# A change to a kernel

A Trainium2 kernel in raw Bass. Each change is traced through the code before it is run; then its result is given, and at the end why.

## The inputs

From the reference program:

~~~python
kernel_name = 'mk_macaron_d1_jaxref_r4_edfe48'
_drawn_inputs = setup_inputs
def setup_inputs(seed: int=0):
    np.random.seed(seed)
    _w = jnp.asarray
    def _L0_attn_setup():
        import jax, jax.numpy as jnp
        import numpy as np
        B, T, D = (2, 512, 256)
        H = 16
        HD = D // H
        WINDOW = 128
        N_GLOBAL = 1
        SCALE = 1.0 / np.sqrt(HD)
        def _attend_mask(T):
            idx = jnp.arange(T)
            dist = jnp.abs(idx[:, None] - idx[None, :])
            attend = dist <= WINDOW
            glb = idx < N_GLOBAL
            attend = attend | glb[:, None] | glb[None, :]
            return attend
        key = jax.random.key(seed)
        ks = jax.random.split(key, 5)
        scale_w = 1.0 / np.sqrt(D)
        return {'x': jax.random.normal(ks[0], (B, T, D), dtype=jnp.float32), 'Wq': jax.random.normal(ks[1], (D, D), dtype=jnp.float32) * scale_w, 'Wk': jax.random.normal(ks[2], (D, D), dtype=jnp.float32) * scale_w, 'Wv': jax.random.normal(ks[3], (D, D), dtype=jnp.float32) * scale_w, 'Wo': jax.random.normal(ks[4], (D, D), dtype=jnp.float32) * scale_w}
    _L0_attn_in = _L0_attn_setup()
    def _L0_ffn_setup():
        import jax, jax.numpy as jnp
        import numpy as np
        CAPACITY_FACTOR = 1.25
        key = jax.random.key(seed)
        ks = jax.random.split(key, 6)
        B, S, H, E = (4, 1024, 256, 8)
        scale = 1.0 / np.sqrt(H)
        return {'tokens': jax.random.normal(ks[0], (B, S, H), dtype=jnp.float32), 'gate_w': jax.random.normal(ks[1], (E, H), dtype=jnp.float32) * scale, 'w1': jax.random.normal(ks[2], (E, H, H), dtype=jnp.float32) * scale, 'b1': jax.random.normal(ks[3], (E, H), dtype=jnp.float32) * 0.01, 'w2': jax.random.normal(ks[4], (E, H, H), dtype=jnp.float32) * scale, 'b2': jax.random.normal(ks[5], (E, H), dtype=jnp.float32) * 0.01}
    _L0_ffn_in = _L0_ffn_setup()
    _d = {'L0_attn_x': _L0_attn_in['x'], 'L0_attn_Wq': _L0_attn_in['Wq'], 'L0_attn_Wk': _L0_attn_in['Wk'], 'L0_attn_Wv': _L0_attn_in['Wv'], 'L0_attn_Wo': _L0_attn_in['Wo'], 'L0_ffn_gate_w': _L0_ffn_in['gate_w'], 'L0_ffn_w1': _L0_ffn_in['w1'], 'L0_ffn_b1': _L0_ffn_in['b1'], 'L0_ffn_w2': _L0_ffn_in['w2'], 'L0_ffn_b2': _L0_ffn_in['b2']}
    _x0 = _d['L0_attn_x']
    _d['L0_attn_x'] = jax.random.normal(jax.random.fold_in(jax.random.key(seed), 1), (4, 2048, 256), dtype=_x0.dtype)
    del _x0
    return _d
def setup_inputs(seed=0):
    import zlib
    import numpy as np
    out = dict(_drawn_inputs(seed))
    spreads = {}
    factors = {}
    for name, (base, spread) in spreads.items():
        noise = np.random.default_rng([zlib.crc32(name.encode()), seed]).standard_normal(out[name].shape)
        drawn = base * np.exp(spread * noise) if base else spread * noise
        out[name] = jnp.asarray(drawn.astype(out[name].dtype))
    for name, factor in factors.items():
        out[name] = (out[name] * factor).astype(out[name].dtype)
    return out
~~~

## The kernel

This version passes the check below. Parts that the changes do not touch are left out, as marked.

~~~python
import concourse.bass as bass
from concourse import mybir
from contextlib import ExitStack
FP32 = mybir.dt.float32
BF16 = mybir.dt.bfloat16
I32 = mybir.dt.int32
ALU = mybir.AluOpType
ACT = mybir.ActivationFunctionType
AX = mybir.AxisListType
B, T, D = 4, 2048, 256
H, HD = 16, 16
E = 8
# ... lines 13 to 17 left out
P = 128
NT = T // P
KC = D // P
HG = 4
NG = H // HG
SP = 32
VW = HD + 1
WIN = 2 * WINDOW + SP
# ... lines 26 to 29 left out
C_IDENT = 0
# ... lines 31 to 36 left out
def build(nc, x, wqk, wback, wv, wo, gate, w1, b1, w2, b2, consts, x1, out):
    ctx = ExitStack()
    with ctx:
        def sb(name, shape, dt=FP32):
            return ctx.enter_context(nc.sbuf_tensor(name, shape, dt))
# ... lines 42 to 48 stand in the diff
        xn = sb("xn", [P, 4, D])
        wo_turned = sb("wo_turned", [P, KC, D])
        gate_fold = sb("gate_fold", [P, KC, E])
        gate_sum = sb("gate_sum", [P, E])
# ... lines 53 to 63 left out
        wv_sb = sb("wv_sb", [P, KC, D])
        wo_sb = sb("wo_sb", [P, KC, D])
        gate_sb = sb("gate_sb", [P, KC, E])
        con = sb("con", [P, C_END])
# ... lines 68 to 74 stand in the diff
        s0T = sb("s0T", [P, NT, H])
        row_max = sb("row_max", [P, 2, HG, NT])
        p0_arg = sb("p0_arg", [P, NT, HG])
        p0 = sb("p0", [P, 2, NT, HG])
# ... lines 79 to 105 left out
        ident = con[:, C_IDENT:C_IDENT + P]
        band = [con[:, C_BAND + i * WIN:C_BAND + (i + 1) * WIN] for i in range(3)]
        pick = con[:, C_PICK:C_PICK + NG * SP].rearrange("p (g c) -> p g c", g=NG)
        diag = con[:, C_DIAG:C_DIAG + H * VW]
        rank = con[:, C_RANK:C_RANK + E]
        v_heads = v_sb[:, :, 0:H * VW].rearrange("p t (h c) -> p t h c", c=VW)
# ... lines 112 to 118 stand in the diff
                 "peak_ready", "peak0_ready", "sg_ready", "pg_ready", "pg_pads",
# ... lines 120 to 126 stand in the diff
        sems = {n: ctx.enter_context(nc.semaphore(n)) for n in names}
        nums = [s.num for s in sems.values()]
        assert max(nums) - min(nums) + 1 == len(nums)
        S = sems
# ... lines 131 to 228 left out
        def experts(src, dst, flags):
# ... lines 230 to 239 left out
            with nc.Fori(0, N // 512) as c:
                norm_tokens(load=lambda sp: sp.dma_start(x_ring[0][:, :, :], chunk_of(src, c))
                            .then_inc(S["x_ring0"], 16))
                with nc.Fori(0, E) as e:
                    kept = nc.values_load(flags[0:1, bass.ds(e, 1)], min_val=0, max_val=1)
                    with nc.If(kept != 0):
                        with nc.Block() as block:
                            @block.sync
                            def _(sp):
                                for to, frm in ((w1_sb, w1[bass.ds(e, 1)].rearrange("o p k n -> p (o k) n")),
# ... lines 250 to 252 left out
                                    sp.dma_start(to, frm).then_inc(S["setup_in"], 16)
# ... lines 254 to 281 left out
                            def _(dve):
                                dve.wait_ge(S["pool_step"], 1)
                                for t in range(4):
                                    dve.wait_ge(S["pe_step"], KC + t + 1)
                                    dve.scalar_tensor_tensor(out=x_ring[0][:, t, :], in0=banks[2 + t][:, 0:D],
                                                             scalar=weight[:, t:t + 1], in1=x_ring[0][:, t, :],
                                                             op0=ALU.mult, op1=ALU.add)
                        reset()
                with nc.Block() as block:
                    @block.sync
                    def _(sp):
                        sp.dma_start(chunk_of(dst, c), x_ring[0][:, :, :]).then_inc(S["stored"], 16)
# ... lines 294 to 310 stand in the diff
            opens, begins, ends = {}, {}, {}
            def opening(step, quarter, *event):
                opens.setdefault(4 * step + quarter, []).append(event)
            def begin(step, quarter, *event):
                begins.setdefault(4 * step + quarter, []).append(event)
            def end(step, quarter, *event):
                ends.setdefault(4 * step + quarter, []).append(event)
            def norm(i, step):
                for t in range(4):
                    opening(step + 3, t, "NORM", i, t)
                for p in range(2):
                    begin(step + 4, 3, "XT", i, p)
                    opening(step + 5, 0, "XT_IN", i, p)
                begin(step + 7, 2, "GATE", i)
                opening(step + 7, 3, "GATE_IN", i)
            order = []
# ... lines 327 to 333 stand in the diff
                if phase == "EARLY":
                    end(step - 4 if b else -24, 0, "LOAD", i)
                else:
                    late = step - 4
                    end(late - 1, 0, "LOAD", i)
                    for p in range(2):
                        begin(late, 1, "TURN_ATTN", i, p)
# ... lines 341 to 353 left out
            for n in range(NG * nb):
                for c in range(4):
# ... lines 356 to 360 left out
                    opening(t, done, "PIECE1", n, c)
                    end(t, done, "REST", n, c)
                    opening(t, done + 2, "PIECE2", n, c)
                    end(t, done + 2, "PIECE3", n, c)
                    end(t + 5, 3, "STACK", n, c)
                end(NT * n + NT - 1, 3, "KEY0", n)
                begin(NT * n + NT, 0, "TURN_MAX", n)
# ... lines 368 to 375 stand in the diff
                    for part in range(4):
                        if u < 7:
                            begin(r + 10 + 2 * u, part, "VALUES", b, u, part)
                        else:
                            begin(r + 23, 1 + part // 2, "VALUES", b, u, part)
                    if u < 7:
                        opening(r + 11 + 2 * u, 0, "VALUES_IN", b, u)
# ... lines 383 to 385 left out
                for stage, t in enumerate((-5, -1, 3, 7, 11, 15, 23, 27, 31) if b else (1, 3, 5, 7, 9, 11, 23, 27, 31)):
                    for part in range(FIRST_PARTS[stage]):
                        begin(r + t, 3 + part // 2, "FIRST", b, stage, part)
                    late = (FIRST_PARTS[stage] + 1) // 2
# ... lines 390 to 392 left out
            if first:
# ... lines 394 to 396 left out
                for half in range(2):
                    begin(2 + 4 * half, 3, "FOLD", half)
                    opening(3 + 4 * half, 0, "FOLD_IN", half)
                last = max(max(opens), max(ends)) // 4 + 1
                for part, at in enumerate((NT * NG * nb + 1, last)):
                    for op in range(ROUTE_OPS[part]):
                        end(at, 4 * op + 3 if part == 0 else op, "ROUTE", part, op)
                end(last, ROUTE_OPS[1], "COUNT")
            return order, opens, begins, ends
# ... lines 406 to 415 stand in the diff
            steps = range(min(ends) // 4, max(max(opens), max(ends)) // 4 + 1)
            events = []
            for k in steps:
                pv, b = k - LAG_PV, k - LAG_B
                for h in range(HG):
# ... lines 421 to 437 stand in the diff
            for now, event in enumerate(events):
                kind = event[0]
                if kind in FILLS:
                    key = event[:-1] if kind in PARTED else event
                    if key not in place:
                        free = [i for i in range(2) if emptied[i] is not None]
# ... lines 444 to 453 left out
        def attend(nb, dram, batch_at, tiles_at, first):
            order, events, place = schedule(nb, first)
# ... lines 456 to 465 left out
            def bank_of(*key):
                return misc[place[key][0]]
            def filled(*key):
                m, n = place[key]
                return S[f"misc_full{m}"], n + 1
            def emptied(*key):
                m, n = place[key]
                return S[f"misc_free{m}"], n + 1
            def claim(pe, *key):
                m, n = place[key]
                if n:
                    pe.wait_ge(S[f"misc_free{m}"], n)
            def full_sem(*key):
                return S[f"misc_full{place[key][0]}"]
            def free_sem(*key):
                return S[f"misc_free{place[key][0]}"]
# ... lines 482 to 501 left out
            def route_view(part):
                first_tile, end_tile = ROUTE_TILES[part]
# ... lines 504 to 513 left out
            with nc.Block() as block:
                @block.sync
                def _(sp):
# ... lines 517 to 530 left out
                    for kind, *n in events:
# ... lines 532 to 553 left out
                        elif kind == "STACK":
# ... lines 555 to 560 left out
                            for piece, ready in enumerate(("piece1_ready", "piece2_ready", "piece3_ready")):
                                sp.wait_ge(S[ready], i + 1)
                                for t in range(TERMS):
                                    at = slice(HD * t, HD * (t + 1))
# ... lines 565 to 586 left out
                def _(pe):
# ... lines 588 to 591 left out
                    for kind, *n in events:
# ... lines 593 to 600 left out
                            last.then_inc(full_sem("XT", i, p), 1)
                        elif kind == "GATE":
# ... lines 603 to 611 left out
                            for t in range(4):
                                for k in range(KC):
                                    for s in range(4):
                                        at = P * t + SP * s
# ... lines 616 to 621 left out
                            last.then_inc(full_sem("GATE", i), 1)
# ... lines 623 to 642 left out
                            last.then_inc(full_sem("FOLD", half), 1)
# ... lines 644 to 655 left out
                            last.then_inc(full_sem("TURN_ATTN", i, p), 1)
# ... lines 657 to 670 left out
                                last.then_inc(full_sem("PROJECT", i, p), 1)
                        elif kind == "QK":
                            g, c, part = n
                            half, k = divmod(part, KC)
                            if part == 0:
                                if g == 0 and c == 0 and first:
                                    pe.wait_ge(S["wqk_ready"], 1)
                                pe.wait_ge(*emptied("XT", early_index[g // NG, c], 1))
                                claim(pe, "QK", g, c)
                            for s in range(4):
                                at = 512 * c + 256 * half
# ... lines 682 to 685 left out
                            if part == 3:
                                last.then_inc(full_sem("QK", g, c), 1)
                        elif kind == "VALUES":
                            b, u, part = n
                            t, k = divmod(part, KC)
                            if part == 0:
                                pe.wait_ge(*emptied("XT", early_index[b, u // 2], 1))
                                claim(pe, "VALUES", b, u)
                            for s in range(4):
                                at = (2 * u + t) * P + SP * s
# ... lines 696 to 698 left out
                            if part == 3:
                                last.then_inc(full_sem("VALUES", b, u), 1)
                        elif kind == "FIRST":
                            b, stage, part = n
                            m = bank_of("FIRST", b, stage)
                            if stage == 0:
                                pe.wait_ge(*emptied("XT", early_index[b, 0], 1))
                                claim(pe, "FIRST", b, stage)
                                for g in range(NG):
                                    for k in range(KC):
                                        for s in range(4):
                                            at = slice(SP * s, SP * (s + 1))
                                            last = pe.matmul(m[at, g:g + 1], wqk_sb[:, g, k, at], xnT[:, k, 0:1],
                                                             start=(k == 0), stop=(k == KC - 1))
                            elif stage == 1:
                                pe.wait_ge(*emptied("FIRST", b, 0))
                                pe.wait_ge(S["wback_in"], 32 * (b + 1))
                                claim(pe, "FIRST", b, stage)
                                for k in range(KC):
                                    for g in range(NG):
                                        for s in range(4):
                                            at = k * P + SP * s
# ... lines 721 to 723 left out
                            elif stage == 2:
                                half, k = divmod(part, KC)
                                if part == 0:
                                    pe.wait_ge(*emptied("FIRST", b, 1))
                                    pe.wait_ge(*emptied("XT", early_index[b, 3], 1))
                                    claim(pe, "FIRST", b, stage)
                                for g in range(4):
                                    at = 512 * g + 256 * half
# ... lines 732 to 734 left out
                            elif stage == 3:
                                pe.wait_ge(*emptied("FIRST", b, 2))
# ... lines 737 to 740 left out
                            elif stage == 4:
                                pe.wait_ge(S["peak_ready"], b + 1)
                                claim(pe, "FIRST", b, stage)
                                last = pe.transpose(m[0:1, 0:P], small[:, 0:1], ident)
                            elif stage == 5:
                                pe.wait_ge(*emptied("FIRST", b, 4))
                                claim(pe, "FIRST", b, stage)
                                last = pe.matmul(m[:, 0:H], ones[0:1, :], small[0:1, 32:32 + H],
# ... lines 749 to 755 stand in the diff
                            elif stage == 7:
                                if part == 0:
                                    pe.wait_ge(S["pg_ready"], b + 1)
                                    pe.wait_ge(S["pg_pads"], b + 1)
                                    pe.wait_ge(*emptied("VALUES", b, NT // 2 - 1))
                                    claim(pe, "FIRST", b, stage)
# ... lines 762 to 765 left out
                            elif stage == 8:
                                pe.wait_ge(*emptied("FIRST", b, 7))
# ... lines 768 to 770 left out
                            if part == FIRST_PARTS[stage] - 1:
                                last.then_inc(full_sem("FIRST", b, stage), 1)
# ... lines 773 to 788 left out
                        elif kind == "TURN_MAX":
# ... lines 790 to 792 left out
                            pe.transpose(bank_of("TURN_MAX", g)[0:NT * HG, 0:P],
                                         row_max[:, g % 2, :, :].rearrange("p h t -> p (h t)"), ident)\
                              .then_inc(full_sem("TURN_MAX", g), 1)
                        elif kind == "B":
# ... lines 797 to 804 left out
                            if i >= len(b_ring):
                                pe.wait_ge(S["exp_ready"], i - len(b_ring) + 1)
                            for s in range(4):
                                start, final = max(c0, SP * s), min(c1, SP * s + WIN)
                                last = pe.matmul(
                                    b_ring[i % len(b_ring)][SP * s:SP * (s + 1), start:final],
                                    k_stack[g % 2][0:SROWS, h, WINDOW + P * j + SP * s:WINDOW + P * j + SP * (s + 1)],
                                    q_stack[g % 2][0:SROWS, h, P * (j - 1) + start:P * (j - 1) + final],
# ... lines 813 to 834 stand in the diff
                            pe.wait_ge(S["route_step"], sum(ROUTE_OPS))
                            for i, (array, more) in enumerate(((0, False), (1, True), (2, False))):
                                to = b_ring[0][0:1, 0:E] if array == 0 else b_ring[0][0:1, E:2 * E]
# ... lines 838 to 851 stand in the diff
                        act.wait_ge(S["pads_ready"], 1)
                    for kind, *n in events:
                        if kind == "NORM":
                            i, t = n
                            if t == 0:
                                act.wait_ge(S["shift_ready"], i + 1)
                                if early_count[i]:
                                    act.wait_ge(*filled("XT", early[early_count[i] - 1], 1))
# ... lines 860 to 862 left out
                        elif kind == "FOLD_IN":
                            half, = n
                            act.wait_ge(*filled("FOLD", half))
                            if half == 0:
                                act.activation(wo_turned[:, :, :],
                                               bank_of("FOLD", 0)[:, :].rearrange("p (k n) -> p k n", k=KC), ACT.Copy)\
                                   .then_inc(free_sem("FOLD", 0), 1)
                            else:
                                act.activation(gate_sum[:, :], bank_of("FOLD", 1)[:, E * KC:E * (KC + 1)], ACT.Copy)\
                                   .then_inc(S["fold_ready"], 1)
                                act.activation(gate_fold[:, :, :], bank_of("FOLD", 1)[:, 0:E * KC]
                                               .rearrange("p (k e) -> p k e", k=KC), ACT.Copy)\
                                   .then_inc(free_sem("FOLD", 1), 1)
                        elif kind == "XT_IN":
                            i, p = n
                            act.wait_ge(*filled("XT", i, p))
                            act.activation(turned(i)[:, :, 2 * P * p:2 * P * (p + 1)],
                                           bank_of("XT", i, p)[:, :].rearrange("p (k n) -> p k n", k=KC),
                                           ACT.Copy).then_inc(free_sem("XT", i, p), 1)
                        elif kind == "TURN_ATTN_IN":
                            i, p = n
                            _, _, b, c = order[i]
                            if c == 0 and p == 0:
                                act.wait_ge(S["peak_ready"], min(b + 2, nb))
                            act.wait_ge(*filled("TURN_ATTN", i, p))
                            act.activation(attnT[:, p, :, :],
                                           bank_of("TURN_ATTN", i, p)[:, :].rearrange("p (k n) -> p k n", k=KC),
                                           ACT.Copy).then_inc(free_sem("TURN_ATTN", i, p), 1)
                        elif kind == "PIECE1":
# ... lines 892 to 895 left out
                            act.wait_ge(*filled("QK", g, c))
                            act.activation(pieces[i % 2][:, 0, :], bank_of("QK", g, c)[:, :], ACT.Copy)\
                               .then_inc(S["piece1_ready"], 1)
                        elif kind == "PIECE2":
                            g, c = n
                            i = 4 * g + c
                            act.wait_ge(*emptied("QK", g, c))
                            act.activation(pieces[i % 2][:, 1, :], rest[:, :], ACT.Copy)\
                               .then_inc(S["piece2_ready"], 1)
                        elif kind == "VALUES_IN":
                            b, u = n
                            act.wait_ge(*filled("VALUES", b, u))
                            act.activation(v_heads[:, 2 * u:2 * u + 2, :, 0:HD],
                                           bank_of("VALUES", b, u)[:, :].rearrange("p (t h c) -> p t h c", t=2, c=HD),
                                           ACT.Copy).then_inc(free_sem("VALUES", b, u), 1)
                        elif kind == "FIRST_OUT":
                            b, stage = n
                            act.wait_ge(*filled("FIRST", b, 2))
                            act.activation(strip_rows, bank_of("FIRST", b, 2)[:, :], ACT.Copy)\
                               .then_inc(free_sem("FIRST", b, 2), 1)
                        elif kind == "FIRST_IN" and n[1] == 5:
                            b, stage = n
                            act.wait_ge(*emptied("FIRST", b, 5))
                            act.activation(pgT[:, :, 0:H], sg_arg, ACT.Exp, scale=LOGIT_SCALE)\
                               .then_inc(S["pg_ready"], 1)
                        elif kind == "EXP0":
                            g, = n
                            act.wait_ge(S["p0_arg_ready"], g + 1)
                            if g >= 2:
                                act.wait_ge(S["glob_ready"], 4 * (g - 1))
                            act.activation(p0[:, g % 2, :, :], p0_arg[:, :, :], ACT.Exp,
                                           scale=LOGIT_SCALE).then_inc(S["p0_ready"], 1)
                        elif kind == "B":
# ... lines 929 to 936 stand in the diff
                                           ACT.Exp, scale=LOGIT_SCALE).then_inc(S["exp_ready"], 1)
                        elif kind == "K_ONES":
                            h, = n
                            act.activation(k_stack[1][KROWS:SROWS, h, :].rearrange("p (a b) -> p a b", b=P),
                                           ones[KROWS:SROWS, :].unsqueeze(1)
                                           .to_broadcast([SROWS - KROWS, (T + 2 * WINDOW) // P, P]),
                                           ACT.Copy).then_inc(S["k_ones1"], 1)
                        elif kind == "ROUTE" and n[1] == 1:
                            part, _ = n
# ... lines 946 to 964 stand in the diff
                            _, phase, b, c = order[i]
                            tiles = slice(4 * c, 4 * c + 4)
                            pool.wait_ge(S["moments_ready"], 4 * i + 4)
                            if i:
# ... lines 969 to 986 left out
                            else:
                                late = i - early_count[i]
                                pool.tensor_tensor(mean_move[:, :], mean_var[:, i % 2, :, 0], neg_mean[:, b % 2, tiles],
                                                   ALU.add).then_inc(S["move_ready"], 1)
# ... lines 991 to 995 left out
                                pool.wait_ge(S["moved"], 2 * late + 1)
                                pool.wait_ge(*emptied("GATE", i))
                                pool.tensor_tensor(late_move[:, :, :], late_raw[:, late_at(i), :, :], late_move[:, :, :],
                                                   ALU.subtract).then_inc(S["moved"], 1)
                                pool.wait_ge(S["moved"], 2 * late + 2)
# ... lines 1001 to 1004 left out
                        elif kind == "BASE":
                            i, = n
                            _, _, b, c = order[i]
                            pool.wait_ge(*emptied("GATE", early_index[b, c]))
                            pool.wait_ge(S["shift_ready"], early_index[b, c] + 1)
                            late = i - early_count[i]
                            if late == 0 and first:
                                pool.wait_ge(S["fold_ready"], 1)
                            if late >= 2:
                                pool.wait_ge(*emptied("GATE", late_index[divmod(late - 2, 4)]))
# ... lines 1015 to 1023 left out
                        elif kind == "FIRST" and n[1] == 2 and n[2] == 0:
                            b, stage, part = n
                            pool.wait_ge(*filled("FIRST", b, 1))
                            pool.memset(pgT[:, :, H:SP], 0.0).then_inc(S["pg_pads"], 1)
                        elif kind == "CUT":
                            n, = n
                            g, j = divmod(n, NT)
                            pool.wait_ge(S["exp_ready"], HG * (n + 1))
                            if j > 0:
                                part = probs[:, j % 4, :, 0:P]
                                pool.affine_select(out=part, in_=part, compare_op=ALU.is_ge, fill=0.0,
                                                   base=0, pattern=[[0, HG], [1, P]],
                                                   channel_multiplier=-1).then_inc(S["band_ready"], 1)
                            if j < NT - 1:
                                part = probs[:, j % 4, :, 2 * P:3 * P]
                                pool.affine_select(out=part, in_=part, compare_op=ALU.is_ge, fill=0.0,
                                                   base=0, pattern=[[0, HG], [-1, P]],
                                                   channel_multiplier=1).then_inc(S["band_ready"], 1)
                        elif kind == "GLOB":
# ... lines 1043 to 1049 left out
                            at = VW * HG * (g % NG)
# ... lines 1051 to 1057 left out
                def _(dve):
# ... lines 1059 to 1067 left out
                    for kind, *n in events:
# ... lines 1069 to 1082 left out
                        elif kind == "ROUTE":
# ... lines 1084 to 1118 left out
                            else:
                                at = slice(0, 64) if part == 0 and op == 17 else slice(64, 112) if part == 0 else slice(0, 16)
# ... lines 1121 to 1138 left out
                        elif kind == "GATE_IN":
# ... lines 1140 to 1145 left out
                                   .then_inc(free_sem("GATE", i), 1)
                            else:
                                late = i - early_count[i]
# ... lines 1149 to 1153 left out
                                   .then_inc(free_sem("GATE", i), 1)
# ... lines 1155 to 1161 left out
                               .then_inc(free_sem("PROJECT", i, p), 1)
# ... lines 1163 to 1168 left out
                            dve.tensor_tensor(rest[:, :], bank_of("QK", g, c)[:, :], pieces[i % 2][:, 0, :],
                                              ALU.subtract).then_inc(free_sem("QK", g, c), 1)
                        elif kind == "FIRST_IN":
                            b, stage = n
                            m = bank_of("FIRST", b, stage)
                            done = free_sem("FIRST", b, stage)
# ... lines 1175 to 1184 left out
                            elif stage == 2:
                                dve.wait_ge(*emptied("FIRST", b, 2))
                                dve.tensor_reduce(small[:, 0:1], strip_rows, AX.X, ALU.max)\
                                   .then_inc(S["peak_ready"], 1)
                            elif stage == 3:
                                turned_rows = m[:, :].rearrange("p (c g e) -> p g c e", c=4, g=4)
                                dve.tensor_copy(s0T[:, :, :].rearrange("p (g c) h -> p g c h", g=4),
                                                turned_rows[:, :, :, H:2 * H]).then_inc(S["s0_ready"], 1)
# ... lines 1193 to 1198 left out
                            elif stage == 5:
                                dve.wait_ge(*emptied("FIRST", b, 3))
                                dve.tensor_tensor(sg_arg, sg_arg, m[:, 0:H].unsqueeze(1).to_broadcast([P, NT, H]),
                                                  ALU.subtract).then_inc(done, 1)
                            elif stage == 6:
                                if b:
                                    dve.wait_ge(S["glob_ready"], 4 * NG * b)
                                dve.tensor_copy(v0_all[:, :], m[:, 0:H * VW]).then_inc(done, 1)
                            elif stage == 7:
                                dve.tensor_tensor(masked_o0, m[:, 0:H * VW], diag, ALU.mult).then_inc(done, 1)
                            elif stage == 8:
                                dve.tensor_copy(o0_row, m[0:1, 0:H * VW]).then_inc(done, 1)
                                dve.wait_ge(*emptied("FIRST", b, 8))
                                heads = o0_row.rearrange("p (h c) -> p h c", c=VW)
                                dve.reciprocal(small[0:1, 48:48 + H], heads[:, :, HD]).then_inc(S["row_recip"], 1)
# ... lines 1214 to 1217 left out
                        elif kind == "KEY0":
# ... lines 1219 to 1221 left out
                            head = HG * (g % NG)
# ... lines 1223 to 1235 left out
                        elif kind == "MAX":
                            g, = n
                            head = HG * (g % NG)
                            if g:
                                dve.wait_ge(S["max_stacked"], MAX_STACKED * g)
                                dve.wait_ge(S["p0_ready"], g)
                            dve.wait_ge(*filled("TURN_MAX", g))
# ... lines 1243 to 1246 left out
                            dve.scalar_tensor_tensor(out=neg_rest[:, :], in0=top, scalar=-1.0,
                                                     in1=neg_max[0][:, :], op0=ALU.mult, op1=ALU.subtract)\
                               .then_inc(free_sem("TURN_MAX", g), 1)
                            dve.wait_ge(*emptied("TURN_MAX", g))
# ... lines 1251 to 1255 left out
                            dve.tensor_tensor(
                                p0_arg[:, 1:NT, :], s0T[:, 1:NT, head:head + HG],
                                row_max[:, g % 2, :, 1:NT].rearrange("p h t -> p t h"), ALU.subtract)\
                               .then_inc(S["p0_diff"], 1)
# ... lines 1260 to 1284 stand in the diff
                                .rearrange("p t (h c) -> p t h c", c=HD),
                                o_add[:, :, :, 0:HD],
                                recip[:, :, :].unsqueeze(3).to_broadcast([P, 4, HG, HD]), ALU.mult)\
                               .then_inc(S["attn_ready"], 1)
                            if g % NG == NG - 1 and quartet == 0:
                                dve.wait_ge(S["attn_ready"], n + 1)
# ... lines 1291 to 1370 left out
~~~

## The check

Each version is built for the chip and then run in the instruction-level simulator with its race detector on. The run must end, and the outputs must be finite and agree with the reference within bounds. A version can fail by a data race, a semaphore race, a deadlock, NaN or inf, wrong values, a read of memory that it has not written, or a refusal by the build. The simulator fills memory that was never written with NaN and refuses most reads of bytes that still belong to an earlier tile.

## Change 1, to the kernel above

~~~diff
--- before.py
+++ after.py
@@ -42,7 +42,7 @@
         q_stack = [sb(f"q_stack{i}", [P, HG, T], BF16) for i in range(2)]
         k_stack = [sb(f"k_stack{i}", [P, HG, T + 2 * WINDOW], BF16) for i in range(2)]
         xnT = sb("xnT", [P, KC, T])
-        v_sb = sb("v_sb", [P, NT, H * VW + SP - VW])
+        v_sb = sb("v_sb", [P, NT, H * VW])
         probs = sb("probs", [P, 4, HG, 3 * P])
         attn = sb("attn", [P, NT, D])
         x_ring = [sb(f"x_ring{i}", [P, 4, D]) for i in range(3)]
@@ -68,7 +68,6 @@
         ones = sb("ones", [P, P])
         neg_half = sb("neg_half", [P, 4])
         v0_all = sb("v0_all", [P, H * VW])
-        o_raw = sb("o_raw", [P, 4 * P])
         o_add = sb("o_add", [P, 4, HG, VW])
         glob_term = sb("glob_term", [P, 4, HG, VW])
         recip = sb("recip", [P, 4, HG])
@@ -112,7 +111,7 @@
         banks = [ctx.enter_context(nc.psum_tensor(f"bank{i}", [P, 512], FP32)) for i in range(8)]
         a_ring, b_ring, o_bank, misc = banks[0:3], banks[3:5], banks[5], banks[6:8]
         names = ["setup_in", "wo_in", "x_first0", "x_first1", "x_first2", "x_first3", "x_ring0", "x_ring1", "x_ring2",
-                 "wqk_ready", "pads_ready", "k_ones", "v_pads", "wback_in",
+                 "wqk_ready", "pads_ready", "k_ones", "v_ones", "wback_in",
                  "stats_ready", "moments_ready", "eps_added", "rstd_ready", "shift_ready", "xn_ready",
                  "base_ready", "move_ready", "moved", "fold_ready",
                  "misc_full0", "misc_full1", "misc_free0", "misc_free1",
@@ -120,7 +119,7 @@
                  "row_copied", "row_recip", "row_ready", "first_row", "s0_ready",
                  "piece1_ready", "piece2_ready", "piece3_ready", "stack0", "stack1", "stack2", "stack3",
                  "a_full", "a_free", "key0_ready", "max_piece", "max_rest", "max_stacked", "p0_diff",
-                 "p0_arg_ready", "p0_ready", "b_full", "exp_ready", "band_ready", "pv_done", "o_copied",
+                 "p0_arg_ready", "p0_ready", "b_full", "exp_ready", "band_ready", "pv_done", "recip_ready",
                  "glob_ready", "o_added", "attn_ready", "stored", "stored0", "stored1", "stored2",
                  "route_step", "route_exp", "counted", "compared", "found", "k_ones1",
                  "pe_step", "dve_step", "act_step", "pool_step"]
@@ -294,17 +293,20 @@
                         sp.wait_ge(S["stored"], 16)
                 reset()
         LAG_B, LAG_PV = NT + 4, NT + 7
-        LAG_TURN = LAG_PV + 4
+        LAG_OUT = LAG_PV + 4
         STACK_DMAS = 2 * TERMS
         MAX_STACKED = 16 * 3
+        O_SLOTS = 7
+        O_COLS = HG * VW
         Q_TERMS = (0, 0, 1, 1, 0, 2)
         K_TERMS = (0, 1, 1, 0, 2, 0)
         def band_count(n):
             g, j = divmod(n, NT)
             return g * (2 * NT - 2) + min(1 + 2 * j, 2 * NT - 2)
-        def pv_count(n, part):
-            g, i = divmod(n, NT)
-            return g * (3 * NT - 2) + min(3 * i + part, 3 * NT - 2)
+        def slots_of(n):
+            first = 4 * n % O_SLOTS
+            head = min(4, O_SLOTS - first)
+            return ((0, head, first), (head, 4, 0)) if head < 4 else ((0, 4, first),)
         def window(j):
             return (P if j == 0 else 0), (2 * P if j == NT - 1 else 3 * P)
         def stages(nb, first):
@@ -327,7 +329,7 @@
             for b in range(nb):
                 for c in range(4):
                     order.append((NT * NG * b - 20 + 4 * c if b else -16 + 2 * c, "EARLY", b, c))
-                    late = NT * NG * (b + 1) + (24 if b < nb - 1 else LAG_TURN - 15) + 4 * c
+                    late = NT * NG * (b + 1) + (24 if b < nb - 1 else LAG_OUT - 15) + 4 * c
                     order.append((late + 4, "LATE", b, c))
             order.sort(key=lambda item: item[0])
             for i, (step, phase, b, c) in enumerate(order):
@@ -368,8 +370,9 @@
                 opening(NT * n + NT, 1, "MAX", n)
                 opening(NT * n + NT + 1, 0, "EXP0", n)
                 for q in range(4):
-                    begin(LAG_TURN + NT * n + 4 * q, 0, "TURN", 4 * n + q)
-                    end(LAG_TURN + NT * n + 4 * q, 1, "OUT", 4 * n + q)
+                    end(LAG_OUT + NT * n + 4 * q, 0, "OUT_ADD", 4 * n + q)
+                    end(LAG_OUT + NT * n + 4 * q, 1, "OUT_RECIP", 4 * n + q)
+                    end(LAG_OUT + NT * n + 4 * q, 2, "OUT_MULT", 4 * n + q)
             for b in range(nb):
                 r = NT * NG * b
                 for u in range(NT // 2):
@@ -406,10 +409,10 @@
         ROUTE_OPS = (19, 18)
         ROUTE_TILES = ((0, 112), (112, 128))
         FIRST_PARTS = (1, 1, 4, 1, 1, 1, 1, 4, 1)
-        FILLS = ("XT", "TURN_ATTN", "PROJECT", "QK", "TURN_MAX", "TURN", "VALUES", "FIRST", "GATE", "FOLD")
+        FILLS = ("XT", "TURN_ATTN", "PROJECT", "QK", "TURN_MAX", "VALUES", "FIRST", "GATE", "FOLD")
         PARTED = ("PROJECT", "QK", "VALUES", "FIRST")
         EMPTIED = {"XT_IN": "XT", "TURN_ATTN_IN": "TURN_ATTN", "PROJECT_IN": "PROJECT", "REST": "QK", "MAX": "TURN_MAX",
-                   "OUT": "TURN", "VALUES_IN": "VALUES", "FIRST_IN": "FIRST", "GATE_IN": "GATE", "FOLD_IN": "FOLD"}
+                   "VALUES_IN": "VALUES", "FIRST_IN": "FIRST", "GATE_IN": "GATE", "FOLD_IN": "FOLD"}
         def schedule(nb, first):
             order, opens, begins, ends = stages(nb, first)
             items = NT * NG * nb
@@ -421,17 +424,14 @@
                     events += opens.get(4 * k + h, [])
                     if 0 <= k < items:
                         events.append(("A", k, h))
-                    if 0 <= pv < items and h < 3:
-                        if 0 <= pv % NT + h - 1 < NT:
-                            events.append(("PV", pv, h))
-                        if h == 2 and pv % 4 == 3:
-                            events.append(("COPY_OUT", pv // 4))
+                    if 0 <= pv < items:
+                        events.append(("PV", pv, h))
                     if 0 <= b < items:
                         events.append(("B", b, h))
                     events += begins.get(4 * k + h, []) + ends.get(4 * k + h, [])
                 if 0 <= b < items:
                     events.append(("CUT", b))
-                q, turn = divmod(k + 3 - LAG_TURN, 4)
+                q, turn = divmod(k + 3 - LAG_OUT, 4)
                 if turn == 0 and 0 <= q < items // 4:
                     events.append(("GLOB", q))
             place, count, emptied, at = {}, [0, 0], [-1, -1], {}
@@ -749,7 +749,7 @@
                                                  start=True, stop=True)
                             elif stage == 6:
                                 pe.wait_ge(*emptied("VALUES", b, 0))
-                                pe.wait_ge(S["v_pads"], 1)
+                                pe.wait_ge(S["v_ones"], 1)
                                 claim(pe, "FIRST", b, stage)
                                 last = pe.matmul(m[:, 0:H * VW], ones[0:1, :], v_sb[0:1, 0, 0:H * VW],
                                                  start=True, stop=True)
@@ -813,22 +813,25 @@
                                     start=True, stop=True)
                             last.then_inc(S["b_full"], 1)
                         elif kind == "PV":
-                            n, part = n
+                            n, h = n
                             g, i = divmod(n, NT)
-                            j = i - 1 + part
-                            if g % NG == 0 and part == 2 and j % 2 == 0 or n % (NG * NT) == 0 and part == 1:
-                                pe.wait_ge(*emptied("VALUES", g // NG, j // 2))
-                            pe.wait_ge(S["band_ready"], band_count(NT * g + j))
-                            start, final = part == 0 or i == 0 and part == 1, part == 2 or j == NT - 1
-                            if start and n % 4 == 0 and n:
-                                pe.wait_ge(S["o_copied"], n // 4)
-                            for h in range(HG):
-                                head = HG * (g % NG) + h
-                                last = pe.matmul(
-                                    o_bank[SP * h:SP * (h + 1), P * (i % 4):P * (i % 4 + 1)],
-                                    v_sb[:, j, VW * head:VW * head + SP],
-                                    probs[:, j % 4, h, P * (i - j + 1):P * (i - j + 2)],
-                                    start=start, stop=final)
+                            keys = range(max(i - 1, 0), min(i + 2, NT))
+                            if h == 0:
+                                if g % NG == 0 and (i == 0 or i % 2 == 1 and i + 1 < NT):
+                                    pe.wait_ge(*emptied("VALUES", g // NG, (i + 1) // 2))
+                                pe.wait_ge(S["band_ready"], band_count(NT * g + keys[-1]))
+                                if n >= O_SLOTS:
+                                    pe.wait_ge(S["o_added"], (n - O_SLOTS) // 4 + 1)
+                            head = HG * (g % NG) + h
+                            to = O_COLS * (n % O_SLOTS) + VW * h
+                            for j in keys:
+                                for s in range(4):
+                                    at = P * (i - j + 1) + SP * s
+                                    last = pe.matmul(
+                                        o_bank[SP * s:SP * (s + 1), to:to + VW],
+                                        probs[:, j % 4, h, at:at + SP],
+                                        v_sb[:, j, VW * head:VW * (head + 1)],
+                                        start=j == keys[0], stop=j == keys[-1])
                             last.then_inc(S["pv_done"], 1)
                         elif kind == "COUNT":
                             pe.wait_ge(S["exp_ready"], HG * NT * NG * nb)
@@ -838,14 +841,6 @@
                                 last = pe.matmul(to, ones[:, 0:1], counts[:, array, :],
                                                  start=array < 2, stop=not more)
                             last.then_inc(S["counted"], 1)
-                        elif kind == "TURN":
-                            n, = n
-                            pe.wait_ge(S["o_copied"], n + 1)
-                            claim(pe, "TURN", n)
-                            for i in range(4):
-                                last = pe.transpose(bank_of("TURN", n)[:, P * i:P * (i + 1)],
-                                                    o_raw[:, P * i:P * (i + 1)], ident)
-                            last.then_inc(full_sem("TURN", n), 1)
                 @block.scalar
                 def _(act):
                     if first:
@@ -929,8 +924,8 @@
                             n, h = n
                             g, j = divmod(n, NT)
                             c0, c1 = window(j)
-                            if n >= 4 and h == 0:
-                                act.wait_ge(S["pv_done"], pv_count(n - 3, 0))
+                            if n >= 4:
+                                act.wait_ge(S["pv_done"], HG * (n - 3) + h + 1)
                             i = HG * n + h
                             act.wait_ge(S["b_full"], i + 1)
                             act.activation(probs[:, j % 4, h, c0:c1], b_ring[i % len(b_ring)][:, c0:c1],
@@ -946,19 +941,12 @@
                             _, wide, _ = route_view(part)
                             act.wait_ge(S["route_step"], ROUTE_OPS[0] * part + 2)
                             act.activation(wide[1], wide[0], ACT.Exp).then_inc(S["route_exp"], 1)
-                        elif kind == "COPY_OUT":
-                            n, = n
-                            act.wait_ge(S["pv_done"], pv_count(4 * n + 3, 2))
-                            if n:
-                                act.wait_ge(*filled("TURN", n - 1))
-                            act.activation(o_raw[:, :], o_bank[:, :], ACT.Copy).then_inc(S["o_copied"], 1)
                 @block.gpsimd
                 def _(pool):
                     if first:
                         pool.memset(k_stack[0][KROWS:SROWS, :, :], 1.0).then_inc(S["k_ones"], 1)
                         pool.wait_ge(S["k_ones"], 1)
-                    pool.memset(v_heads[:, :, :, HD], 1.0)
-                    pool.memset(v_sb[:, :, H * VW:], 0.0).then_inc(S["v_pads"], 1)
+                    pool.memset(v_heads[:, :, :, HD], 1.0).then_inc(S["v_ones"], 1)
                     for kind, *n in events:
                         if kind == "RSTD":
                             i, = n
@@ -1260,25 +1248,31 @@
                             dve.memset(p0_arg[:, 0, :], MASKED)
                             dve.wait_ge(S["p0_diff"], g + 1)
                             dve.memset(p0_arg[0:1, 1, :], MASKED).then_inc(S["p0_arg_ready"], 1)
-                        elif kind == "OUT":
+                        elif kind == "OUT_ADD":
+                            n, = n
+                            dve.wait_ge(S["pv_done"], 4 * HG * (n + 1))
+                            dve.wait_ge(S["glob_ready"], n + 1)
+                            if n:
+                                dve.wait_ge(S["attn_ready"], n)
+                            for tile, end_tile, slot in slots_of(n):
+                                count = end_tile - tile
+                                last = dve.tensor_tensor(
+                                    o_add[:, tile:end_tile, :, :].rearrange("p t h c -> p (t h c)"),
+                                    o_bank[:, O_COLS * slot:O_COLS * (slot + count)],
+                                    glob_term[:, tile:end_tile, :, :].rearrange("p t h c -> p (t h c)"), ALU.add)
+                            last.then_inc(S["o_added"], 1)
+                        elif kind == "OUT_RECIP":
+                            n, = n
+                            dve.wait_ge(S["o_added"], n + 1)
+                            dve.reciprocal(recip[:, :, :], o_add[:, :, :, HD]).then_inc(S["recip_ready"], 1)
+                        elif kind == "OUT_MULT":
                             n, = n
                             g, quartet = divmod(n, 4)
                             if g == 0:
                                 dve.wait_ge(*normed(early_index[0, quartet]))
                             elif g % NG == 0:
                                 dve.wait_ge(*filled("TURN_ATTN", late_index[g // NG - 1, quartet], 1))
-                            dve.wait_ge(*filled("TURN", n))
-                            dve.wait_ge(S["glob_ready"], n + 1)
-                            if n:
-                                dve.wait_ge(S["attn_ready"], n)
-                            dve.tensor_tensor(
-                                o_add[:, :, :, :].rearrange("p t h c -> p (t h) c"),
-                                bank_of("TURN", n)[:, :].rearrange("p (th c) -> p th c", c=SP)[:, :, 0:VW],
-                                glob_term[:, :, :, :].rearrange("p t h c -> p (t h) c"), ALU.add)\
-                               .then_inc(S["o_added"], 1)
-                            dve.wait_ge(S["o_added"], n + 1)
-                            dve.reciprocal(recip[:, :, :], o_add[:, :, :, HD]).then_inc(free_sem("TURN", n), 1)
-                            dve.wait_ge(*emptied("TURN", n))
+                            dve.wait_ge(S["recip_ready"], n + 1)
                             at = HG * HD * (g % NG)
                             dve.tensor_tensor(
                                 attn[:, 4 * quartet:4 * quartet + 4, at:at + HG * HD]
~~~

### Trace

1. The hunks in order.
- `v_sb` loses its 15 padding columns per tile, and `o_raw` is removed.
- The name `v_pads` becomes `v_ones`, and `o_copied` becomes `recip_ready`.
- `LAG_TURN` is renamed `LAG_OUT`; `O_SLOTS = 7`, `O_COLS = 68` and `slots_of` appear; `pv_count` goes.
- `TURN`/`OUT` become `OUT_ADD`, `OUT_RECIP` and `OUT_MULT`. `TURN` leaves the fills of the `misc` banks.
- `PV` is now one event per tile and head.
- FIRST stage 6 waits on `v_ones`.
- PV on PE now has 32 columns of `probs` stationary and 17 columns of `v_sb` moving. It writes slot `n % 7` of `o_bank`.
- PE's TURN and ACT's COPY_OUT are removed. ACT's exp waits on `pv_done` per head.
- Pool's pad memset is removed. DVE adds straight from `o_bank`.

2. Shapes and operands. The output is `o_bank[32s:32s+32, to:to+17]`, lhsT is `probs` [128 keys, 32 queries], and rhs is `v_sb` [128, 17]. All three are FP32 and contract over 128. The highest column is 68*6 + 17*3 + 17 = 476, inside the 512 of one bank. The output partitions start at 0, 32, 64 and 96. For i = 5, j = 4, `at` = 256 + 32s, the third block of key tile 4, which holds queries of tile 5. For j = 6, `at` = 32s, the first block. The matmul is legal and the indices are right. SBUF shrinks.

3. Do the accumulation groups disturb each other? For one head the order is j outer, s inner. Quadrant s gets start at `keys[0]`, then accumulates, and stops at `keys[-1]`. Head h+1 starts in the same quadrant only after that. The PSUM page says that `first_mm` clears bits over bank × quadrant and leaves data, so finished slots keep their sums. One group is open per quadrant at a time, so no sum is lost.

4. `slots_of`. n=0 gives (0,4,0). n=1: first 4, head 3, so (0,3,4),(3,4,0): tiles 4,5,6 in slots 4,5,6 and tile 7 in slot 0. n=3: first 5, head 2, so (0,2,5),(2,4,0): tiles 12, 13 in slots 5, 6 and 14, 15 in 0, 1. All of these agree with `n % 7`. The DVE add has one PSUM input, `o_bank`, and `glob_term` is in SBUF, so it is a legal operand pair.

5. Slot reuse. PV n=7 overwrites tile 0 and waits `o_added` >= 1. n=10 overwrites tile 3 and also needs 1. n=11 overwrites tile 4 and needs 2. The same bytes are protected by `(n - O_SLOTS) // 4 + 1`.

6. Is anything circular? PV 7 sits at step LAG_PV+7 = 30, and OUT_ADD 0 at step 27 needs `pv_done` >= 16, met by tile 3 at step 26. PV 11 at step 34 needs OUT_ADD 1, from step 31, which needs tiles to 7. OUT_ADD 1 also needs `attn_ready` 1, from OUT_MULT 0 in step 27. GLOB q is placed three steps before LAG_OUT + 4q; most of its body is left out. No cycle shows.

7. The exp's wait. For n=4, h=0, `pv_done` must be 4*1+0+1 = 5, which is PV(1,0). The slot j%4 = 0 held key tile 0, last read by PV tile 1. For n=10, h=3 it is 32, PV(7,3), the last reader of tile 6. PE emits PV(k-23,h) before B(k-20,h), so each exp's PV wait is for an earlier event. This closes.

8. `band_ready`. For i=0, keys are 0 and 1, and the count is `band_count(1)` = 3. For i=15, keys[-1]=15 gives min(31,30)=30. The wait at h=0 covers the other heads, because CUT treats all four at once after `HG * (n + 1)` exps.

9. `v_sb` readiness. i=0 waits VALUES 0, which holds tiles 0 and 1. i=1 waits VALUES 1, i=13 waits VALUES 7, and i=14 needs tile 15, already covered. For the next batch, VALUES u is issued at r+10+2u. By then PV has passed i = 3+2u at least in part, and tile 2u+1's last reader is i = 2u+2. The TensorE page says matmuls complete in program order, so `filled("VALUES")` covers that reader. With u=7 the step is r+23, after the last PV at r+22. The ones column is written by Pool under `v_ones`, and no read goes beyond column 271 now: `VW * (head + 1)` is at most 272.

10. DVE temporaries. OUT_RECIP waits `o_added`, OUT_MULT waits `recip_ready`, and the next OUT_ADD waits `attn_ready` n. Reads and rewrites of `o_add` and `recip` are ordered.

11. Now `o_bank` as a whole bank. Formerly PE's first write of each quartet after the first waited on `o_copied`, so ACT's read of the bank never met a PE write. Which line now keeps PE out while DVE reads? OUT_ADD 0 begins on `pv_done` >= 16. PE next reaches PV(4, 0): n=4 is not >= 7, so there is no `o_added` wait. Its other waits are band, VALUES where due, and earlier events. PE writes slot 4, columns 272-339, in quadrants 0 to 3, while DVE reads columns 0-271 of the same bank in all 128 partitions. Neither waits for the other. Tiles 5 and 6 likewise have no wait.

12. Does it recur? OUT_ADD 1 starts on `pv_done` >= 32, after tile 7. PV 8, 9 and 10 need only `o_added` >= 1, already met. So three tiles of each quartet are free to overlap with the add. The columns are disjoint, yet the PSUM page counts this as a collision: TensorE write against VectorE read in one bank × quadrant raises `PSUM_COLLISION` even at disjoint columns, and the readers mostly get wrong data.

13. Could another chain order them? PV 4 needs `band_ready` for tile 5, which comes from exps and Pool cuts, none of which waits on OUT_ADD 0. B and A use other banks. DVE work between them, such as REST or MAX, may gate some PE events, but those stand before OUT_ADD 0 in DVE order or do not wait for it. PV(4,0) is at quarter 0 of step 27, ahead of OUT_ADD 0's place in the event list, so nothing placed after OUT_ADD can protect it either.

14. The remaining places. Removing TURN takes its claim, full and free together, and the schedule derives the new `misc` counts. The printed lines show no remaining use of `o_copied`, `v_pads` or `pv_count`; left-out lines cannot be judged.

15. Weighing. Data flow, slot arithmetic and semaphore counts hold, and no deadlock shows. The one fault is the unordered PE write and DVE read of `o_bank`, first possible at quartet 0 with tile 4. The forecast is a PSUM bank conflict reported as a race. The remaining doubt is whether the detector works by bank or only by bytes, in which case the values would come out right.

Verdict before the run: it fails with a data race (chance of passing: 30 in 100).

### Result

The version failed with a data race.

~~~text
PsumBankConflict: PSUM bank conflict (core 0): DVE READ(bank5) and the earlier PE WRITE(bank5) both use PSUM bank 5, partitions 0-31, and nothing orders them: the earlier instruction is PE instruction #1291 and engine DVE is only synchronized with PE instructions through #1270.
Prior Instruction I-2800 :  PE Matmult out=[dt.float32@bank5_set+289:[[512, 32], [1, 17]]] in=[dt.float32@v_sb_set+833:[[4352, 128], [1, 17]], dt.float32@probs_set+5248:[[6144, 128], [1, 32]]] start_tensor_calc=True stop_tensor_calc=False tile_size=(128, 32) tile_position=(0, 0) 
Current Instruction I-33921 : DVE TensorTensor wait:S[glob_ready]>=1 out=[dt.float32@o_add_set:[[272, 128], [1, 272]]] in=[dt.float32@bank5_set:[[512, 128], [1, 272]], dt.float32@glob_term_set:[[272, 128], [1, 272]]] op=AluOpType.add  update:S[o_added]++1
~~~

## Trying a fix

Steps 11 to 13 found it: output column 289 is slot 4, head 1 of tile 4, written while OUT_ADD 0 reads bank 5. PE must wait on `o_added` at every quartet; placing `OUT_ADD` one quarter earlier puts it before that wait.

~~~diff
--- before.py
+++ after.py
@@ -371,5 +371,5 @@
                 opening(NT * n + NT + 1, 0, "EXP0", n)
                 for q in range(4):
-                    end(LAG_OUT + NT * n + 4 * q, 0, "OUT_ADD", 4 * n + q)
+                    end(LAG_OUT + NT * n + 4 * q - 1, 3, "OUT_ADD", 4 * n + q)
                     end(LAG_OUT + NT * n + 4 * q, 1, "OUT_RECIP", 4 * n + q)
                     end(LAG_OUT + NT * n + 4 * q, 2, "OUT_MULT", 4 * n + q)
@@ -821,6 +821,6 @@
                                     pe.wait_ge(*emptied("VALUES", g // NG, (i + 1) // 2))
                                 pe.wait_ge(S["band_ready"], band_count(NT * g + keys[-1]))
-                                if n >= O_SLOTS:
-                                    pe.wait_ge(S["o_added"], (n - O_SLOTS) // 4 + 1)
+                                if n and n % 4 == 0:
+                                    pe.wait_ge(S["o_added"], n // 4)
                             head = HG * (g % NG) + h
                             to = O_COLS * (n % O_SLOTS) + VW * h
~~~

PV 4 now waits for `o_added` 1, PV 8 for 2, so PE writes and DVE reads of `o_bank` alternate; slot reuse is covered too. OUT_ADD 0 moves to step 26, quarter 3, after PV(3, 3) and after GLOB 0 at step 24, so the new wait points backwards in the event list. The remaining risk is a dependency in left-out lines, such as GLOB's waits, or a fault hidden behind this one. Chance of passing: 85 in 100.

The patched version passed the check.

The patched version passed: the bank conflict is gone and no second fault shows. It was not run on a chip. It cures the fault by ordering every later quartet behind the previous add; quartet 0 has no such wait (`if n and n % 4 == 0:`), so "at every quartet" is too wide. The message shows that nothing orders the write against the read, not that the two ran at once, so "written while" says more than the run does. Moving `OUT_ADD` was not tested alone. The seven slots no longer let PE run ahead of the add, and four would now do.

## Why change 1 failed

The deciding rule, from the PSUM page, is that different engines must be ordered per bank × quadrant, even at disjoint columns. In the passing kernel `o_copied` held back the first write of each quartet after the first.

On a chip, overlapping accesses raise `PSUM_COLLISION` and mostly corrupt the reader, so the hazard is real there too; how often they would overlap is not run.

The trace in hindsight. The forecast was right, and steps 11 and 12 decided it. Step 13 rightly found no other chain for the pair that the run reports. Steps 11 and 12 go further than the printed code shows in saying that all three tiles are free to overlap: tiles 5 and 6 lack a direct `o_added` wait, but left-out lines for the `A` events could order them behind the add, and the message names only tile 4. For those two tiles, step 13's "those stand before OUT_ADD 0 in DVE order or do not wait for it" has the same gap. The doubt in step 15 is settled: the detector goes by bank and partitions, not by bytes alone. Step 6 rested partly on left-out `GLOB` lines. The patched version ran to its end with a stricter `o_added` wait, but with `OUT_ADD` one quarter earlier, so it does not settle the failing version's own order.

To carry over. When a PSUM bank is cut into slots that two engines use, check the waits per bank × quadrant; a slot-reuse wait that protects only the bytes leaves accesses to the other slots in the same quadrant free to collide.
